# A change to a kernel

A Trainium2 kernel in raw Bass. Each change is traced through the code before it is run; then its result is given, and at the end why.

## The kernel

This version passes the check below.

~~~python
from contextlib import ExitStack
import concourse.bass as bass
from concourse import mybir
ALU = mybir.AluOpType
ACT = mybir.ActivationFunctionType
F32 = mybir.dt.float32
F32R = mybir.dt.float32r
I32 = mybir.dt.int32
U32 = mybir.dt.uint32
P = 128
BANK = 512
GROUPS = (4, 3, 3, 3) * 2
DMA = 16
def pair_rows(n_feat, first_row):
    def row(i, j):
        a, b = min(i, j % n_feat), max(i, j % n_feat)
        return first_row + a * n_feat - a * (a + 1) // 2 + b - a - 1
    near = [[row(i, i + 1 + 3 * q + t) for t in range(3)] for i in range(n_feat) for q in range(4)]
    far = [[row(n_feat // 3 * t + r, n_feat // 3 * t + r + 13) for t in range(3)] for r in range(n_feat // 3)]
    return near + far
def dlrm_program(nc, dense, indices, tables, bw0, bb0, bw1, bb1, bw2, bb2,
                 tw0, tb0, tw1, tb1, tw2, tb2, tw3, tb3, tw4, tb4, pair_row, table_ends, out):
    B, n_dense = dense.shape
    n_tab, vocab, emb = tables.shape
    CHUNKS = B // P
    NF = n_tab + 1
    n1, n2, n3, n4 = tw0.shape[1], tw1.shape[1], tw2.shape[1], tw3.shape[1]
    U0, U1 = bw0.shape[1], bw1.shape[1]
    K1, K2, K3 = n1 // P, n2 // P, n3 // P
    NG = len(GROUPS)
    FIRST = [sum(GROUPS[:g]) for g in range(NG)]
    ZS = 16
    ZR = P // ZS
    JA = 14
    PK = NF * (NF - 1) // 2 // 3
    JW = NF + 13
    assert (emb, NF, n1, n2, n3, n4) == (P, 27, 1024, 1024, 512, 256) and sum(GROUPS) == n_tab
    with ExitStack() as ctx:
        def sem(name):
            return ctx.enter_context(nc.semaphore(name))
        place = [(nc.sbuf_base + 31) // 32 * 32]
        def at(name, shape, dt, offset):
            return nc.alloc_sbuf_tensor_at(name, shape, dt, offset=offset)
        def new(name, shape, dt=F32):
            size = 4
            for n in shape[1:]:
                size *= n
            offset = place[0]
            place[0] += (size + 31) // 32 * 32
            return at(name, shape, dt, offset), offset
        def parts(name, shape):
            hi, hi_at = new(name + "_hi", shape, F32R)
            lo, lo_at = new(name + "_lo", shape, F32R)
            return hi, lo, at(name + "_raw", shape, F32, lo_at), hi_at, lo_at
        w1h, w1l, w1raw, _, _ = parts("w1", [PK, 3, n1])
        w2h, w2l, w2raw, _, _ = parts("w2", [P, K1, n2])
        w3h, w3l, w3raw, w3_at, _ = parts("w3", [P, K2, n3])
        w4h, w4l, w4raw, _, _ = parts("w4", [P, K3, n4])
        feat, _ = new("feat", [P, P, NF])
        rh, _ = new("pair_hi", [PK, 3, P], F32R)
        rl, _ = new("pair_lo", [PK, 3, P], F32R)
        rraw = rl[:, :, :].bitcast(F32)
        h1h, h1_at = new("h1_hi", [P, K1, P], F32R)
        h1l, h1l_at = new("h1_lo", [P, K1, P], F32R)
        h2h, h2_at = new("h2_hi", [P, K2, P], F32R)
        h2l, h2l_at = new("h2_lo", [P, K2, P], F32R)
        h3h, h3_at = new("h3_hi", [P, K3, P], F32R)
        h3l, _ = new("h3_lo", [P, K3, P], F32R)
        gat, _ = new("gathered", [P, n_tab, emb])
        zs, zs_at = new("gram", [P, JA, P])
        xpart, _ = new("xpart", [P, n1])
        sums, _ = new("sums", [P, n1])
        sums3, _ = new("sums3", [P, n3])
        b1, _ = new("b1", [P, n2])
        b2, _ = new("b2", [P, n3])
        b3, _ = new("b3", [P, n4])
        w5, _ = new("w5", [P, n4])
        b5, _ = new("b5", [P, 1])
        xT, _ = new("xT", [P, B])
        ident, _ = new("ident", [P, P])
        rows, _ = new("rows", [P, CHUNKS * n_tab], U32)
        prow, _ = new("prow", [PK, 3], U32)
        ends, _ = new("table_ends", [n_tab, 2])
        dotc, _ = new("dotc", [P, 1])
        logit, _ = new("logit", [P, CHUNKS])
        prob, _ = new("prob", [P, CHUNKS])
        assert place[0] <= nc.sbuf_usable_end, place[0] - nc.sbuf_usable_end
        w0h = at("w0_hi", [P, n1], F32R, h1_at)
        w0l = at("w0_lo", [P, n1], F32R, h1l_at)
        w0raw = at("w0_raw", [P, n1], F32, h1l_at)
        b0 = at("b0", [P, n1], F32, h2_at)
        xh = at("x_hi", [P, B], F32R, h2l_at)
        xl = at("x_lo", [P, B], F32R, h2l_at + 4 * B)
        stage2 = at("share_stage", [P, n1], F32, h3_at)
        idx_i = at("idx_i", [n_tab, B], I32, zs_at)
        idx_n = at("idx_n", [n_tab, B], F32, zs_at + 4 * B)
        idx_f = at("idx_f", [n_tab, B], F32, zs_at + 8 * B)
        early = [w3_at]
        def new_early(name, shape, dt=F32):
            size = 4
            for n in shape[1:]:
                size *= n
            early[0] += (size + 31) // 32 * 32
            return at(name, shape, dt, early[0] - (size + 31) // 32 * 32)
        bot0 = new_early("bot0", [P, U0 // P, B])
        bot1 = new_early("bot1", [P, U1 // P, B])
        bw0s = new_early("bw0s", [n_dense, U0])
        bw1s = new_early("bw1s", [P, U0 // P, U1])
        bw2s = new_early("bw2s", [P, U1 // P, emb])
        den = new_early("den", [P, CHUNKS * n_dense])
        denT = new_early("denT", [n_dense, B])
        brow = new_early("brow", [7, P])
        bcol = new_early("bcol", [P, 7])
        assert early[0] <= w3_at + 2 * 4 * K2 * n3
        feat_ps = [ctx.enter_context(nc.psum_tensor(f"feat_ps{i}", [P, BANK], F32)) for i in range(2)]
        gram_ps = [ctx.enter_context(nc.psum_tensor(f"gram_ps{i}", [P, BANK], F32)) for i in range(2)]
        sum_ps = [ctx.enter_context(nc.psum_tensor(f"sum_ps{i}", [P, BANK], F32)) for i in range(2)]
        turn_ps = [ctx.enter_context(nc.psum_tensor(f"turn_ps{i}", [P, BANK], F32)) for i in range(2)]
        early_ps = [sum_ps[0], sum_ps[1], gram_ps[0], gram_ps[1]]
        share_ps = [gram_ps if c == 1 else sum_ps for c in range(CHUNKS)]
        GRAM = NF * (JW + 1) * P
        gram_dram = nc.dram_tensor("gram_dram", (CHUNKS * GRAM,), F32, kind="Internal").ap()
        xpart_dram = nc.dram_tensor("xpart_dram", ((CHUNKS - 1) * P * n1,), F32, kind="Internal").ap()
        idx_in, den_in, bias_in = sem("idx_in"), sem("den_in"), sem("bias_in")
        bw0_in, bot_w_in = sem("bw0_in"), sem("bot_w_in")
        prow_in, b0_in, tail_in = sem("prow_in"), sem("b0_in"), sem("tail_in")
        w0_in, w4_in = sem("w0_in"), sem("w4_in")
        w1_in = [sem(f"w1_in{i}") for i in range(3)]
        w2_in = [sem(f"w2_in{i}") for i in range(K1 // 2)]
        w3_in = [sem(f"w3_in{i}") for i in range(K2 // 2)]
        w_hi, w_lo = sem("w_hi"), sem("w_lo")
        ident_step, ident_ready = sem("ident_step"), sem("ident_ready")
        chain = sem("vector_chain")
        late_rows = sem("late_rows_ready")
        early_turned, bcol_ready = sem("early_turned"), sem("bcol_ready")
        bot_full = sem("bot_full")
        bot_act, bot_dve = sem("bot_read_scalar"), sem("bot_read_vector")
        x_hi, x_raw, x_lo = sem("x_hi_ready"), sem("x_ready"), sem("x_lo_ready")
        xp_full = sem("xp_full")
        xp_stored = [sem(f"xp_stored{i}") for i in range(2)]
        xp_loaded = sem("xp_loaded")
        loaded = [sem(f"group_loaded{g}") for g in range(NG)]
        turned = sem("features_turned")
        feat_x, feat_even, feat_odd = sem("feat_x"), sem("feat_even"), sem("feat_odd")
        gram_done = sem("gram_done")
        gram_even, gram_odd = sem("gram_even"), sem("gram_odd")
        gram_stored, pair_loaded = sem("gram_stored"), sem("pair_loaded")
        pair_hi, pair_lo = sem("pair_hi_ready"), sem("pair_lo_ready")
        sum_full = [sem(f"sum_full{i}") for i in range(2)]
        third_full, fourth_full = sem("third_full"), sem("fourth_full")
        sum_read = [sem(f"sum_read{i}") for i in range(2)]
        third_read, fourth_read = sem("third_read"), sem("fourth_read")
        turn_full = [sem(f"turn_full{i}") for i in range(2)]
        turn_hi = [sem(f"turn_hi{i}") for i in range(2)]
        turn_lo = [sem(f"turn_lo{i}") for i in range(2)]
        dot_done, logit_done, prob_done, out_done = (
            sem("dot_done"), sem("logit_done"), sem("prob_done"), sem("out_done"))
        W0, W1, W2, W3, W4 = 0, 1, 4, 4 + K1, 4 + K1 + K2 // 2
        piece = [(w0h[:, :], w0l[:, :], w0raw[:, :], w0_in)]
        piece += [(w1h[:, t, :], w1l[:, t, :], w1raw[:, t, :], w1_in[t]) for t in range(3)]
        piece += [(w2h[:, k, :], w2l[:, k, :], w2raw[:, k, :], w2_in[k // 2]) for k in range(K1)]
        piece += [(w3h[:, k:k + 2, :], w3l[:, k:k + 2, :], w3raw[:, k:k + 2, :], w3_in[k // 2]) for k in range(0, K2, 2)]
        piece += [(w4h[:, :, :], w4l[:, :, :], w4raw[:, :, :], w4_in)]
        block = ctx.enter_context(nc.Block())
        @block.gpsimd
        def _(pool):
            pool.memset(ident[:, :], 0.0).then_inc(ident_step, 1)
            pool.wait_ge(ident_step, 1)
            pool.affine_select(out=ident[:, :], in_=ident[:, :], compare_op=ALU.not_equal, fill=1.0,
                               base=0, pattern=[[-1, P]], channel_multiplier=1).then_inc(ident_ready, 1)
            pool.wait_ge(prow_in, DMA)
            for t in range(3):
                pool.indirect_dma_start(
                    out=w1raw[:, t, :], out_offset=None, in_=tw0,
                    in_offset=bass.IndirectOffsetOnAxis(ap=prow[:, t:t + 1], axis=0),
                ).then_inc(w1_in[t], DMA)
            pool.wait_ge(turn_lo[0], 1)
            all_rows = tables.rearrange("t v e -> (t v) e")
            for c in range(CHUNKS):
                if c == 1:
                    pool.wait_ge(late_rows, 1)
                for g, size in enumerate(GROUPS):
                    if c > 0:
                        pool.wait_ge(turned, NG * (c - 1) + g + 1)
                    for k in range(FIRST[g], FIRST[g] + size):
                        col = c * n_tab + k
                        pool.indirect_dma_start(
                            out=gat[:, k, :], out_offset=None, in_=all_rows,
                            in_offset=bass.IndirectOffsetOnAxis(ap=rows[:, col:col + 1], axis=0),
                        ).then_inc(loaded[g], DMA)
        @block.sync
        def _(sp):
            sp.dma_start(idx_i[:, :], indices).then_inc(idx_in, DMA)
            sp.dma_start(ends[:, :], table_ends).then_inc(idx_in, DMA)
            sp.dma_start(prow[:, :], pair_row).then_inc(prow_in, DMA)
            sp.dma_start(den[:, :], dense.rearrange("(p c) k -> p (c k)", c=CHUNKS)).then_inc(den_in, DMA)
            sp.dma_start(bw0s[:, :], bw0).then_inc(bw0_in, DMA)
            sp.dma_start(brow[0:4, :], bb0.rearrange("(m p) -> m p", p=P)).then_inc(bias_in, DMA)
            sp.dma_start(brow[4:6, :], bb1.rearrange("(m p) -> m p", p=P)).then_inc(bias_in, DMA)
            sp.dma_start(brow[6:7, :], bb2.rearrange("(m p) -> m p", p=P)).then_inc(bias_in, DMA)
            sp.dma_start(bw1s[:, :, :], bw1.rearrange("(k p) n -> p k n", p=P)).then_inc(bot_w_in, DMA)
            sp.dma_start(bw2s[:, :, :], bw2.rearrange("(k p) n -> p k n", p=P)).then_inc(bot_w_in, DMA)
            sp.dma_start(w0raw[:, :], tw0[0:P, :]).then_inc(w0_in, DMA)
            sp.dma_start(b0[:, :], tb0.partition_broadcast(P)).then_inc(b0_in, DMA)
            w2_rows = tw1.rearrange("(k p) n -> p k n", p=P)
            w3_rows = tw2.rearrange("(k p) n -> p k n", p=P)
            def behind(g):
                sp.wait_ge(loaded[g], DMA * GROUPS[g])
            def load_w2(i):
                sp.dma_start(w2raw[:, 2 * i:2 * i + 2, :], w2_rows[:, 2 * i:2 * i + 2, :]).then_inc(w2_in[i], DMA)
            def load_w3(i):
                sp.dma_start(w3raw[:, 2 * i:2 * i + 2, :], w3_rows[:, 2 * i:2 * i + 2, :]).then_inc(w3_in[i], DMA)
            def store_share(c, stage, done):
                sp.wait_ge(sum_read[0], c + 1)
                sp.wait_ge(sum_read[1], c + 1)
                sp.dma_start(xpart_dram[(c - 1) * P * n1:c * P * n1].rearrange("(p n) -> p n", p=P),
                             stage[:, :]).then_inc(done, DMA)
            behind(0)
            load_w2(0)
            behind(1)
            load_w2(1)
            behind(3)
            load_w2(2)
            store_share(1, sums, xp_stored[0])
            behind(5)
            load_w2(3)
            behind(7)
            store_share(2, stage2, xp_stored[1])
            store_share(3, sums, xp_stored[0])
            sp.wait_ge(bot_full, 7)
            sp.wait_ge(x_hi, 1)
            sp.wait_ge(x_raw, 1)
            load_w3(0)
            load_w3(1)
            def pairs_through_dram(start, copied, stored):
                flat = gram_dram[bass.ds(start, GRAM)]
                by_row = flat[0:NF * JW * P].rearrange("(i j b) -> i j b", i=NF, j=JW)
                skewed = flat.rearrange("(i j b) -> i j b", i=NF, j=JW + 1)
                sp.wait_ge(gram_even, copied)
                sp.wait_ge(gram_odd, copied)
                sp.dma_start(by_row[:, JA:NF, :], zs[32:32 + NF, 0:NF - JA, :]).then_inc(gram_stored, DMA)
                sp.dma_start(by_row[0:13, 1:JA, :], zs[0:13, 1:JA, :]).then_inc(gram_stored, DMA)
                sp.dma_start(by_row[14:NF, NF:JW, :], zs[14:NF, 0:13, :]).then_inc(gram_stored, DMA)
                sp.wait_ge(gram_stored, stored)
                sp.dma_start(rraw[0:4 * NF, :, :].rearrange("p t b -> p (t b)"),
                             skewed[:, 1:13, :].rearrange("i (q t) b -> i q (t b)", q=4)).then_inc(pair_loaded, DMA)
                sp.dma_start(rraw[4 * NF:PK, :, :],
                             skewed[:, 13, :].rearrange("(t r) b -> r t b", t=3)).then_inc(pair_loaded, DMA)
            pairs_through_dram(0, ZR, 3 * DMA)
            load_w3(2)
            load_w3(3)
            sp.dma_start(b1[:, :], tb1.partition_broadcast(P)).then_inc(tail_in, DMA)
            sp.dma_start(w4raw[:, :, :], tw3.rearrange("(k p) n -> p k n", p=P)).then_inc(w4_in, DMA)
            sp.dma_start(b2[:, :], tb2.partition_broadcast(P)).then_inc(tail_in, DMA)
            sp.dma_start(b3[:, :], tb3.partition_broadcast(P)).then_inc(tail_in, DMA)
            sp.dma_start(w5[:, :], tw4.rearrange("n o -> (n o)").partition_broadcast(P)).then_inc(tail_in, DMA)
            sp.dma_start(b5[:, :], tb4.partition_broadcast(P)).then_inc(tail_in, DMA)
            sp.wait_ge(xp_stored[0], 2 * DMA)
            sp.wait_ge(xp_stored[1], DMA)
            with sp.Fori(0, CHUNKS - 1) as c:
                shared = sp.snap(2 * c + CHUNKS + 1)
                copied = sp.snap(ZR * c + 2 * ZR)
                stored = sp.snap(3 * DMA * c + 6 * DMA)
                xpart_at = sp.snap(c * (P * n1))
                gram_at = sp.snap((c + 1) * GRAM)
                sp.wait_ge(sum_read[0], shared)
                sp.wait_ge(sum_read[1], shared)
                sp.dma_start(xpart[:, :], xpart_dram[bass.ds(xpart_at, P * n1)].rearrange("(p n) -> p n", p=P)).then_inc(xp_loaded, DMA)
                pairs_through_dram(gram_at, copied, stored)
            sp.wait_ge(prob_done, 2)
            sp.dma_start(out.rearrange("(p c) o -> p (c o)", c=CHUNKS), prob[:, :]).then_inc(out_done, DMA)
            sp.wait_ge(out_done, DMA)
        @block.scalar
        def _(act):
            def cut(i):
                act.wait_ge(piece[i][3], DMA)
                act.activation(piece[i][0], piece[i][2], ACT.Copy).then_inc(w_hi, 1)
            def bottom_feature(c):
                act.wait_ge(gram_done, ZR * c)
                act.activation(feat[:, :, 0], xT[:, bass.ds(c * P, P)], ACT.Copy).then_inc(feat_x, 1)
            def features(c, g):
                n = GROUPS[g]
                act.wait_ge(turned, NG * c + g + 1)
                act.activation(feat[:, :, 1 + FIRST[g]:1 + FIRST[g] + n],
                               feat_ps[0][:, 0:n * P].rearrange("p (f b) -> p b f", f=n),
                               ACT.Copy).then_inc(feat_even, 1)
            def gram_out(c, cuts=()):
                act.wait_ge(gram_stored, 3 * DMA * c)
                for r in range(0, ZR, 2):
                    act.wait_ge(gram_done, ZR * c + r + 1)
                    table = gram_ps[0][0:NF, 0:ZS * NF].rearrange("p (s j) -> p j s", s=ZS)
                    act.activation(zs[0:NF, 0:JA, r * ZS:(r + 1) * ZS], table[:, 0:JA, :],
                                   ACT.Copy).then_inc(gram_even, 1)
                    act.activation(zs[32:32 + NF, 0:NF - JA, r * ZS:(r + 1) * ZS], table[:, JA:NF, :],
                                   ACT.Copy).then_inc(gram_even, 1)
                    for i in cuts[r // 2:r // 2 + 1]:
                        cut(i)
            def pairs(c):
                act.wait_ge(pair_loaded, 2 * DMA * (c + 1))
                act.activation(rh[:, :, :], rraw[:, :, :], ACT.Copy).then_inc(pair_hi, 1)
            def relu_hi(dst, half, count):
                act.wait_ge(turn_full[half], count)
                act.activation(dst, turn_ps[half][:, :].rearrange("p (k b) -> p k b", b=P),
                               ACT.Relu).then_inc(turn_hi[half], 1)
            def bottom_relu(n, dst):
                act.wait_ge(bot_full, n + 1)
                act.activation(dst, early_ps[n % 4][:, :], ACT.Relu, bias=bcol[:, n:n + 1]).then_inc(bot_act, 1)
            act.wait_ge(early_turned, 4)
            act.activation(bcol[:, :], feat_ps[0][:, 0:7], ACT.Copy).then_inc(bcol_ready, 1)
            act.wait_ge(bcol_ready, 1)
            bottom_relu(0, bot0[:, 0, :])
            bottom_relu(2, bot0[:, 2, :])
            cut(W0)
            bottom_relu(4, bot1[:, 0, :])
            for t in range(3):
                cut(W1 + t)
            act.wait_ge(bot_full, 7)
            act.activation(xh[:, :], early_ps[2][:, :], ACT.Relu, bias=bcol[:, 6:7]).then_inc(x_hi, 1)
            features(0, 0)
            act.wait_ge(x_raw, 1)
            act.activation(feat[:, :, 0], xT[:, 0:P], ACT.Copy).then_inc(feat_x, 1)
            cut(W2)
            features(0, 2)
            cut(W2 + 1)
            cut(W2 + 2)
            cut(W2 + 3)
            features(0, 4)
            cut(W2 + 4)
            cut(W2 + 5)
            features(0, 6)
            gram_out(0, (W2 + 6, W2 + 7))
            for i in range(2):
                cut(W3 + i)
            pairs(0)
            relu_hi(h1h[:, 0:4, :], 0, 1)
            relu_hi(h1h[:, 4:8, :], 1, 1)
            for i in (W3 + 2, W3 + 3, W4):
                cut(i)
            def second_out(c):
                relu_hi(h2h[:, 0:4, :], 0, 2 * c + 2)
                relu_hi(h2h[:, 4:8, :], 1, 3 * c + 2)
            with act.Fori(0, CHUNKS - 1) as c:
                bottom_feature(c + 1)
                for g in range(0, NG, 2):
                    features(c + 1, g)
                gram_out(c + 1)
                second_out(c)
                pairs(c + 1)
                relu_hi(h3h[:, :, :], 1, 3 * c + 3)
                relu_hi(h1h[:, 0:4, :], 0, 2 * c + 3)
                relu_hi(h1h[:, 4:8, :], 1, 3 * c + 4)
            second_out(CHUNKS - 1)
            relu_hi(h3h[:, :, :], 1, 3 * CHUNKS)
            for cols, chunks in ((slice(0, CHUNKS - 1), CHUNKS - 1), (slice(CHUNKS - 1, CHUNKS), CHUNKS)):
                act.wait_ge(logit_done, chunks)
                act.activation(prob[:, cols], logit[:, cols], ACT.Sigmoid, bias=b5[:, 0:1]).then_inc(prob_done, 1)
        @block.vector
        def _(dve):
            def cut(i):
                dve.wait_ge(w_hi, i + 1)
                dve.tensor_tensor(piece[i][1], piece[i][2], piece[i][0].bitcast(F32), ALU.subtract).then_inc(w_lo, 1)
            def features(c, g):
                n = GROUPS[g]
                dve.wait_ge(turned, NG * c + g + 1)
                dve.tensor_copy(feat[:, :, 1 + FIRST[g]:1 + FIRST[g] + n],
                                feat_ps[1][:, 0:n * P].rearrange("p (f b) -> p b f", f=n)).then_inc(feat_odd, 1)
            def gram_out(c, cuts=()):
                dve.wait_ge(gram_stored, 3 * DMA * c)
                for r in range(1, ZR, 2):
                    dve.wait_ge(gram_done, ZR * c + r + 1)
                    table = gram_ps[1][0:NF, 0:ZS * NF].rearrange("p (s j) -> p j s", s=ZS)
                    dve.tensor_copy(zs[0:NF, 0:JA, r * ZS:(r + 1) * ZS], table[:, 0:JA, :]).then_inc(gram_odd, 1)
                    dve.tensor_copy(zs[32:32 + NF, 0:NF - JA, r * ZS:(r + 1) * ZS],
                                    table[:, JA:NF, :]).then_inc(gram_odd, 1)
                    for i in cuts[r // 2:r // 2 + 1]:
                        cut(i)
            def pairs(c):
                dve.wait_ge(pair_hi, c + 1)
                dve.tensor_tensor(rl[:, :, :], rraw[:, :, :], rh[:, :, :].bitcast(F32), ALU.subtract).then_inc(pair_lo, 1)
            def add_bias(half, count, bias):
                dve.wait_ge(sum_full[half], count)
                dve.tensor_tensor(sums[:, half * BANK:(half + 1) * BANK], sum_ps[half][:, :], bias,
                                  ALU.add).then_inc(sum_read[half], 1)
            def relu_lo(dst, hi, half, count):
                dve.wait_ge(turn_hi[half], count)
                dve.scalar_tensor_tensor(out=dst, in0=turn_ps[half][:, :].rearrange("p (k b) -> p k b", b=P),
                                         scalar=0.0, in1=hi.bitcast(F32), op0=ALU.max,
                                         op1=ALU.subtract).then_inc(turn_lo[half], 1)
            def third_sums(c):
                dve.wait_ge(third_full, c + 1)
                dve.tensor_tensor(sums3[:, :], gram_ps[0][:, :], b2[:, :], ALU.add).then_inc(third_read, 1)
            def last_layer(c):
                dve.wait_ge(fourth_full, c + 1)
                dve.tensor_tensor(sums3[:, 0:n4], gram_ps[1][:, 0:n4], b3[:, :], ALU.add).then_inc(fourth_read, 1)
                dve.wait_ge(fourth_read, c + 1)
                last = isinstance(c, int)
                dot = logit[:, c:c + 1] if last else dotc[:, :]
                dve.scalar_tensor_tensor(out=sums3[:, n4:2 * n4], in0=sums3[:, 0:n4], scalar=0.0,
                                         in1=w5[:, :], op0=ALU.max, op1=ALU.mult,
                                         accum_out=dot).then_inc(logit_done if last else dot_done, 1)
                if last:
                    return
                dve.wait_ge(dot_done, c + 1)
                dve.tensor_copy(logit[:, bass.ds(c, 1)], dotc[:, :]).then_inc(logit_done, 1)
            steps = [0]
            def link(ins):
                steps[0] += 1
                ins.then_inc(chain, 1)
                dve.wait_ge(chain, steps[0])
            dve.wait_ge(idx_in, 2 * DMA)
            given, wrapped, row = (x[:, :].rearrange("f (p c) -> f c p", c=CHUNKS) for x in (idx_i, idx_n, idx_f))
            first_chunk, later_chunks = slice(0, 1), slice(1, CHUNKS)
            for cs in (first_chunk, later_chunks):
                link(dve.tensor_scalar(wrapped[:, cs, :], given[:, cs, :], 0.0, float(vocab), ALU.is_lt, ALU.mult))
                link(dve.scalar_tensor_tensor(out=row[:, cs, :], in0=wrapped[:, cs, :], scalar=ends[:, 0:1],
                                              in1=given[:, cs, :], op0=ALU.add, op1=ALU.add))
                link(dve.tensor_scalar(row[:, cs, :], row[:, cs, :], ends[:, 0:1], ends[:, 1:2], ALU.max, ALU.min))
                if cs == first_chunk:
                    dve.wait_ge(early_turned, 1)
                    dve.tensor_copy(rows[:, 0:n_tab], turn_ps[0][:, 0:n_tab]).then_inc(turn_lo[0], 1)
            dve.wait_ge(early_turned, 2)
            dve.tensor_copy(denT[:, :], turn_ps[1][0:n_dense, :]).then_inc(turn_lo[1], 1)
            dve.wait_ge(early_turned, 3)
            dve.tensor_copy(rows[:, n_tab:CHUNKS * n_tab],
                            gram_ps[1][:, 0:(CHUNKS - 1) * n_tab]).then_inc(late_rows, 1)
            dve.wait_ge(bcol_ready, 1)
            def bottom_relu(n, dst):
                dve.wait_ge(bot_full, n + 1)
                return dve.tensor_scalar(dst, early_ps[n % 4][:, :], bcol[:, n:n + 1], 0.0, ALU.add, ALU.max)
            bottom_relu(1, bot0[:, 1, :]).then_inc(bot_dve, 1)
            bottom_relu(3, bot0[:, 3, :]).then_inc(bot_dve, 1)
            cut(W0)
            bottom_relu(5, bot1[:, 1, :]).then_inc(bot_dve, 1)
            for t in range(3):
                cut(W1 + t)
            dve.wait_ge(x_hi, 1)
            bottom_relu(6, xT[:, :]).then_inc(x_raw, 1)
            dve.wait_ge(x_raw, 1)
            dve.tensor_tensor(xl[:, :], xT[:, :], xh[:, :].bitcast(F32), ALU.subtract).then_inc(x_lo, 1)
            features(0, 1)
            dve.wait_ge(b0_in, DMA)
            def share(c, stage):
                for half in range(2):
                    dve.wait_ge(xp_full, 2 * c + half + 1)
                    dve.tensor_tensor(stage[:, half * BANK:(half + 1) * BANK], share_ps[c][half][:, :],
                                      b0[:, half * BANK:(half + 1) * BANK], ALU.add).then_inc(sum_read[half], 1)
            share(0, xpart)
            share(1, sums)
            features(0, 3)
            cut(W2)
            cut(W2 + 1)
            share(2, stage2)
            features(0, 5)
            dve.wait_ge(xp_stored[0], DMA)
            share(3, sums)
            cut(W2 + 2)
            cut(W2 + 3)
            features(0, 7)
            cut(W2 + 4)
            gram_out(0, (W2 + 5, W2 + 6, W2 + 7))
            for i in range(2):
                cut(W3 + i)
            pairs(0)
            dve.wait_ge(xp_stored[0], 2 * DMA)
            dve.wait_ge(xp_stored[1], DMA)
            add_bias(0, 1, xpart[:, 0:BANK])
            add_bias(1, 1, xpart[:, BANK:2 * BANK])
            relu_lo(h1l[:, 0:4, :], h1h[:, 0:4, :], 0, 1)
            relu_lo(h1l[:, 4:8, :], h1h[:, 4:8, :], 1, 1)
            for i in (W3 + 2, W3 + 3, W4):
                cut(i)
            dve.wait_ge(tail_in, 5 * DMA)
            def second_out(c):
                relu_lo(h2l[:, 0:4, :], h2h[:, 0:4, :], 0, 2 * c + 2)
                add_bias(1, 2 * c + 2, b1[:, BANK:2 * BANK])
                relu_lo(h2l[:, 4:8, :], h2h[:, 4:8, :], 1, 3 * c + 2)
            with dve.Fori(0, CHUNKS - 1) as c:
                for g in range(1, NG, 2):
                    features(c + 1, g)
                add_bias(0, 2 * c + 2, b1[:, 0:BANK])
                gram_out(c + 1)
                second_out(c)
                pairs(c + 1)
                third_sums(c)
                dve.wait_ge(xp_loaded, DMA * (c + 1))
                add_bias(0, 2 * c + 3, xpart[:, 0:BANK])
                relu_lo(h3l[:, :, :], h3h[:, :, :], 1, 3 * c + 3)
                add_bias(1, 2 * c + 3, xpart[:, BANK:2 * BANK])
                relu_lo(h1l[:, 0:4, :], h1h[:, 0:4, :], 0, 2 * c + 3)
                last_layer(c)
                relu_lo(h1l[:, 4:8, :], h1h[:, 4:8, :], 1, 3 * c + 4)
            c = CHUNKS - 1
            add_bias(0, 2 * c + 2, b1[:, 0:BANK])
            second_out(c)
            third_sums(c)
            relu_lo(h3l[:, :, :], h3h[:, :, :], 1, 3 * c + 3)
            last_layer(c)
        @block.tensor
        def _(pe):
            def product(dst, left, right, first, last):
                pe.matmul(dst, left[0], right[0], start=first, stop=False)
                pe.matmul(dst, left[0], right[1], start=False, stop=False)
                return pe.matmul(dst, left[1], right[0], start=False, stop=last)
            def features(c, g):
                n = GROUPS[g]
                pe.wait_ge(loaded[g], DMA * n * (c + 1))
                if g % 2 == 0:
                    pe.wait_ge(feat_even, NG // 2 * c + g // 2)
                else:
                    pe.wait_ge(feat_odd, NG // 2 * c + g // 2)
                for k in range(n):
                    t = pe.transpose(feat_ps[g % 2][:, k * P:(k + 1) * P], gat[:, FIRST[g] + k, :], ident[:, :])
                t.then_inc(turned, 1)
            def gram(c):
                pe.wait_ge(feat_x, c + 1)
                pe.wait_ge(feat_even, NG // 2 * (c + 1))
                pe.wait_ge(feat_odd, NG // 2 * (c + 1))
                for r in range(ZR):
                    if r % 2 == 0:
                        pe.wait_ge(gram_even, 2 * (ZR // 2 * c + r // 2))
                    else:
                        pe.wait_ge(gram_odd, 2 * (ZR // 2 * c + r // 2))
                    for s in range(ZS):
                        sample = feat[:, r * ZS + s, :]
                        m = pe.matmul(gram_ps[r % 2][0:NF, s * NF:(s + 1) * NF], sample, sample, start=True, stop=True)
                    m.then_inc(gram_done, 1)
            def layer(dst, h, w, cols, tiles, count):
                for k in tiles:
                    m = product(dst, (h[0][:, k, :], h[1][:, k, :]), (w[0][:, k, cols], w[1][:, k, cols]),
                                k == 0, k == count - 1)
                return m
            halves = [slice(0, BANK), slice(BANK, 2 * BANK)]
            def first_layer(half, c=None):
                for t in range(3):
                    w = (w1h[:, t, halves[half]], w1l[:, t, halves[half]])
                    pe.matmul(sum_ps[half][:, :], rh[:, t, :], w[0], start=t == 0, stop=False)
                    pe.matmul(sum_ps[half][:, :], rh[:, t, :], w[1], start=False, stop=False)
                if c is not None:
                    pe.wait_ge(pair_lo, c + 1)
                for t in range(3):
                    m = pe.matmul(sum_ps[half][:, :], rl[:, t, :], w1h[:, t, halves[half]], start=False, stop=t == 2)
                m.then_inc(sum_full[half], 1)
            def second_layer(half, tiles):
                m = layer(sum_ps[half][:, :], (h1h, h1l), (w2h, w2l), halves[half], tiles, K1)
                if K1 - 1 in tiles:
                    m.then_inc(sum_full[half], 1)
            def turn(half, src, uses):
                pe.wait_ge(turn_lo[half], 1 + uses)
                for k in range(4):
                    t = pe.transpose(turn_ps[half][:, k * P:(k + 1) * P], src[:, k * P:(k + 1) * P], ident[:, :])
                t.then_inc(turn_full[half], 1)
            def first_and_last(c, before):
                pe.wait_ge(pair_hi, c + 1)
                first_layer(0, c)
                if before is not None:
                    pe.wait_ge(third_read, before + 1)
                    turn(1, sums3[:, :], 3 * before + 2)
                first_layer(1)
                pe.wait_ge(sum_read[0], CHUNKS + 2 * c + 1)
                turn(0, sums[:, 0:BANK], 2 * c)
                if before is not None:
                    fourth_layer(before)
                pe.wait_ge(sum_read[1], CHUNKS + 2 * c + 1)
                turn(1, sums[:, BANK:2 * BANK], 3 * c)
            def fourth_layer(c):
                pe.wait_ge(turn_lo[1], 1 + 3 * c + 3)
                pe.wait_ge(w_lo, W4 + 1)
                layer(gram_ps[1][:, 0:n4], (h3h, h3l), (w4h, w4l), slice(0, n4), range(K3), K3).then_inc(fourth_full, 1)
            def second_and_third(c, nxt):
                pe.wait_ge(turn_lo[0], 1 + 2 * c + 1)
                for k in range(K1):
                    if k == 4:
                        pe.wait_ge(turn_lo[1], 1 + 3 * c + 1)
                    second_layer(0, range(k, k + 1))
                    if nxt is not None and k % 2 == 0:
                        features(nxt, k)
                        features(nxt, k + 1)
                if nxt is not None:
                    gram(nxt)
                    pe.wait_ge(sum_read[0], CHUNKS + 2 * c + 2)
                    turn(0, sums[:, 0:BANK], 2 * c + 1)
                    second_layer(1, range(8))
                else:
                    second_layer(1, range(4))
                    pe.wait_ge(sum_read[0], CHUNKS + 2 * c + 2)
                    turn(0, sums[:, 0:BANK], 2 * c + 1)
                    second_layer(1, range(4, 8))
                pe.wait_ge(w_lo, W3 + 4)
                pe.wait_ge(gram_even, ZR * (c + 1 if nxt is None else c + 2))
                pe.wait_ge(turn_lo[0], 1 + 2 * c + 2)
                third = (gram_ps[0][:, :], (h2h, h2l), (w3h, w3l), slice(0, n3))
                layer(*third, range(2), K2)
                pe.wait_ge(sum_read[1], CHUNKS + 2 * c + 2)
                turn(1, sums[:, BANK:2 * BANK], 3 * c + 1)
                layer(*third, range(2, 4), K2)
                pe.wait_ge(turn_lo[1], 1 + 3 * c + 2)
                layer(*third, range(4, 8), K2).then_inc(third_full, 1)
            def keep_warm(n):
                for _ in range(n):
                    pe.transpose(feat_ps[1][:, 0:P], ident[:, :], ident[:, :])
            pe.wait_ge(ident_ready, 1)
            keep_warm(12)
            pe.wait_ge(chain, 3)
            by_chunk = idx_f[:, :].rearrange("f (p c) -> f c p", c=CHUNKS)
            pe.transpose(turn_ps[0][:, 0:n_tab], by_chunk[:, 0, :], ident[0:n_tab, 0:n_tab]).then_inc(early_turned, 1)
            pe.wait_ge(den_in, DMA)
            for c in range(CHUNKS):
                t = pe.transpose(turn_ps[1][0:n_dense, c * P:(c + 1) * P], den[:, c * n_dense:(c + 1) * n_dense],
                                 ident[:, :])
            t.then_inc(early_turned, 1)
            keep_warm(5)
            pe.wait_ge(chain, 6)
            for c in range(1, CHUNKS):
                t = pe.transpose(gram_ps[1][:, (c - 1) * n_tab:c * n_tab], by_chunk[:, c, :], ident[0:n_tab, 0:n_tab])
            t.then_inc(early_turned, 1)
            pe.wait_ge(bias_in, 3 * DMA)
            pe.transpose(feat_ps[0][:, 0:7], brow[:, :], ident[0:7, 0:7]).then_inc(early_turned, 1)
            pe.wait_ge(turn_lo[1], 1)
            pe.wait_ge(bw0_in, DMA)
            for n in range(4):
                if n == 3:
                    pe.wait_ge(late_rows, 1)
                pe.matmul(early_ps[n][:, :], bw0s[:, n * P:(n + 1) * P], denT[:, :], start=True,
                          stop=True).then_inc(bot_full, 1)
            pe.wait_ge(bot_w_in, 2 * DMA)
            pe.wait_ge(bot_act, 2)
            pe.wait_ge(bot_dve, 2)
            for n in range(2):
                for k in range(4):
                    m = pe.matmul(early_ps[n][:, :], bw1s[:, k, n * P:(n + 1) * P], bot0[:, k, :],
                                  start=k == 0, stop=k == 3)
                m.then_inc(bot_full, 1)
            pe.wait_ge(bot_act, 3)
            pe.wait_ge(bot_dve, 3)
            for k in range(2):
                m = pe.matmul(early_ps[2][:, :], bw2s[:, k, :], bot1[:, k, :], start=k == 0, stop=k == 1)
            m.then_inc(bot_full, 1)
            pe.wait_ge(bcol_ready, 1)
            features(0, 0)
            features(0, 1)
            def share(c):
                if c >= 2:
                    for half in range(2):
                        pe.wait_ge(sum_read[half], 1 if c == 2 else 3)
                x = (xh[:, c * P:(c + 1) * P], xl[:, c * P:(c + 1) * P])
                for half in range(2):
                    product(share_ps[c][half][:, :], x, (w0h[:, halves[half]], w0l[:, halves[half]]),
                            True, True).then_inc(xp_full, 1)
            pe.wait_ge(w_lo, W0 + 1)
            pe.wait_ge(x_lo, 1)
            share(0)
            features(0, 2)
            share(1)
            features(0, 3)
            features(0, 4)
            share(2)
            features(0, 5)
            share(3)
            features(0, 6)
            features(0, 7)
            for half in range(2):
                pe.wait_ge(sum_read[half], 2)
            gram(0)
            keep_warm(44)
            pe.wait_ge(w_lo, W1 + 3)
            for half in range(2):
                pe.wait_ge(sum_read[half], CHUNKS)
            first_and_last(0, None)
            pe.wait_ge(w_lo, W2 + K1)
            with pe.Fori(0, CHUNKS - 1) as c:
                second_and_third(c, c + 1)
                first_and_last(c + 1, c)
            second_and_third(CHUNKS - 1, None)
            pe.wait_ge(third_read, CHUNKS)
            turn(1, sums3[:, :], 3 * CHUNKS - 1)
            fourth_layer(CHUNKS - 1)
_INS = ["r_dense", "r_indices"] + ["L0_rec_" + n for n in (
    "emb_tables", "bw0", "bb0", "bw1", "bb1", "bw2", "bb2", "tw0", "tb0", "tw1", "tb1", "tw2", "tb2",
    "tw3", "tb3", "tw4", "tb4")]
def kernel(**inputs):
    import numpy as np
    import concourse.bacc as bacc
    from concourse.bass_utils import run_bass_kernel_spmd
    nc = bacc.Bacc("TRN2", target_bir_lowering=False, num_devices=1)
    arrays, args = {}, []
    def give(name, a):
        arrays[name] = a
        args.append(nc.dram_tensor(name, a.shape, mybir.dt.from_np(a.dtype), kind="ExternalInput").ap())
    for name in _INS:
        give(f"in_{name}", np.ascontiguousarray(inputs[name]))
    n_tab, vocab, emb = inputs["L0_rec_emb_tables"].shape
    give("pair_row", np.array(pair_rows(n_tab + 1, emb), np.uint32))
    first_rows = np.arange(n_tab, dtype=np.float32) * vocab
    give("table_ends", np.stack([first_rows, first_rows + vocab - 1], axis=1))
    batch = inputs["r_dense"].shape[0]
    args.append(nc.dram_tensor("out_0", (batch, 1), F32, kind="ExternalOutput").ap())
    dlrm_program(nc, *args)
    r = run_bass_kernel_spmd(nc, [arrays], core_ids=[0])
    return r.results[0]["out_0"]
~~~

## The check

Each version is built for the chip and then run in the instruction-level simulator with its race detector on. The run must end, and the outputs must be finite and agree with the reference within bounds. A version can fail by a data race, a semaphore race, a deadlock, NaN or inf, wrong values, a read of memory that it has not written, or a refusal by the build. The simulator fills memory that was never written with NaN and refuses most reads of bytes that still belong to an earlier tile.

## Change 1, to the kernel above

~~~diff
--- before.py
+++ after.py
@@ -111,6 +111,7 @@
         denT = new_early("denT", [n_dense, B])
         brow = new_early("brow", [7, P])
         bcol = new_early("bcol", [P, 7])
+        stage3 = new_early("share_stage3", [P, n1])
         assert early[0] <= w3_at + 2 * 4 * K2 * n3
         feat_ps = [ctx.enter_context(nc.psum_tensor(f"feat_ps{i}", [P, BANK], F32)) for i in range(2)]
         gram_ps = [ctx.enter_context(nc.psum_tensor(f"gram_ps{i}", [P, BANK], F32)) for i in range(2)]
@@ -137,7 +138,7 @@
         bot_act, bot_dve = sem("bot_read_scalar"), sem("bot_read_vector")
         x_hi, x_raw, x_lo = sem("x_hi_ready"), sem("x_ready"), sem("x_lo_ready")
         xp_full = sem("xp_full")
-        xp_stored = [sem(f"xp_stored{i}") for i in range(2)]
+        xp_stored = sem("xp_stored")
         xp_loaded = sem("xp_loaded")
         loaded = [sem(f"group_loaded{g}") for g in range(NG)]
         turned = sem("features_turned")
@@ -210,29 +211,26 @@
                 sp.dma_start(w2raw[:, 2 * i:2 * i + 2, :], w2_rows[:, 2 * i:2 * i + 2, :]).then_inc(w2_in[i], DMA)
             def load_w3(i):
                 sp.dma_start(w3raw[:, 2 * i:2 * i + 2, :], w3_rows[:, 2 * i:2 * i + 2, :]).then_inc(w3_in[i], DMA)
-            def store_share(c, stage, done):
+            def store_share(c, stage):
                 sp.wait_ge(sum_read[0], c + 1)
                 sp.wait_ge(sum_read[1], c + 1)
                 sp.dma_start(xpart_dram[(c - 1) * P * n1:c * P * n1].rearrange("(p n) -> p n", p=P),
-                             stage[:, :]).then_inc(done, DMA)
+                             stage[:, :]).then_inc(xp_stored, DMA)
             behind(0)
             load_w2(0)
             behind(1)
             load_w2(1)
             behind(3)
             load_w2(2)
-            store_share(1, sums, xp_stored[0])
-            behind(5)
+            store_share(1, sums)
+            behind(7)
             load_w2(3)
-            behind(7)
-            store_share(2, stage2, xp_stored[1])
-            store_share(3, sums, xp_stored[0])
+            store_share(2, stage2)
             sp.wait_ge(bot_full, 7)
             sp.wait_ge(x_hi, 1)
             sp.wait_ge(x_raw, 1)
             load_w3(0)
-            load_w3(1)
-            def pairs_through_dram(start, copied, stored):
+            def pairs_through_dram(start, copied, stored, meanwhile=None):
                 flat = gram_dram[bass.ds(start, GRAM)]
                 by_row = flat[0:NF * JW * P].rearrange("(i j b) -> i j b", i=NF, j=JW)
                 skewed = flat.rearrange("(i j b) -> i j b", i=NF, j=JW + 1)
@@ -241,13 +239,17 @@
                 sp.dma_start(by_row[:, JA:NF, :], zs[32:32 + NF, 0:NF - JA, :]).then_inc(gram_stored, DMA)
                 sp.dma_start(by_row[0:13, 1:JA, :], zs[0:13, 1:JA, :]).then_inc(gram_stored, DMA)
                 sp.dma_start(by_row[14:NF, NF:JW, :], zs[14:NF, 0:13, :]).then_inc(gram_stored, DMA)
+                if meanwhile is not None:
+                    meanwhile()
                 sp.wait_ge(gram_stored, stored)
                 sp.dma_start(rraw[0:4 * NF, :, :].rearrange("p t b -> p (t b)"),
                              skewed[:, 1:13, :].rearrange("i (q t) b -> i q (t b)", q=4)).then_inc(pair_loaded, DMA)
                 sp.dma_start(rraw[4 * NF:PK, :, :],
                              skewed[:, 13, :].rearrange("(t r) b -> r t b", t=3)).then_inc(pair_loaded, DMA)
-            pairs_through_dram(0, ZR, 3 * DMA)
+            pairs_through_dram(0, ZR, 3 * DMA, lambda: load_w3(1))
+            store_share(3, stage3)
             load_w3(2)
+            sp.wait_ge(xp_stored, (CHUNKS - 1) * DMA)
             load_w3(3)
             sp.dma_start(b1[:, :], tb1.partition_broadcast(P)).then_inc(tail_in, DMA)
             sp.dma_start(w4raw[:, :, :], tw3.rearrange("(k p) n -> p k n", p=P)).then_inc(w4_in, DMA)
@@ -255,8 +257,6 @@
             sp.dma_start(b3[:, :], tb3.partition_broadcast(P)).then_inc(tail_in, DMA)
             sp.dma_start(w5[:, :], tw4.rearrange("n o -> (n o)").partition_broadcast(P)).then_inc(tail_in, DMA)
             sp.dma_start(b5[:, :], tb4.partition_broadcast(P)).then_inc(tail_in, DMA)
-            sp.wait_ge(xp_stored[0], 2 * DMA)
-            sp.wait_ge(xp_stored[1], DMA)
             with sp.Fori(0, CHUNKS - 1) as c:
                 shared = sp.snap(2 * c + CHUNKS + 1)
                 copied = sp.snap(ZR * c + 2 * ZR)
@@ -430,9 +430,10 @@
             bottom_relu(1, bot0[:, 1, :]).then_inc(bot_dve, 1)
             bottom_relu(3, bot0[:, 3, :]).then_inc(bot_dve, 1)
             cut(W0)
+            cut(W1)
             bottom_relu(5, bot1[:, 1, :]).then_inc(bot_dve, 1)
-            for t in range(3):
-                cut(W1 + t)
+            cut(W1 + 1)
+            cut(W1 + 2)
             dve.wait_ge(x_hi, 1)
             bottom_relu(6, xT[:, :]).then_inc(x_raw, 1)
             dve.wait_ge(x_raw, 1)
@@ -446,23 +447,21 @@
                                       b0[:, half * BANK:(half + 1) * BANK], ALU.add).then_inc(sum_read[half], 1)
             share(0, xpart)
             share(1, sums)
+            cut(W2)
             features(0, 3)
-            cut(W2)
-            cut(W2 + 1)
             share(2, stage2)
             features(0, 5)
-            dve.wait_ge(xp_stored[0], DMA)
-            share(3, sums)
+            share(3, stage3)
+            cut(W2 + 1)
             cut(W2 + 2)
+            features(0, 7)
             cut(W2 + 3)
-            features(0, 7)
             cut(W2 + 4)
             gram_out(0, (W2 + 5, W2 + 6, W2 + 7))
             for i in range(2):
                 cut(W3 + i)
             pairs(0)
-            dve.wait_ge(xp_stored[0], 2 * DMA)
-            dve.wait_ge(xp_stored[1], DMA)
+            dve.wait_ge(xp_stored, (CHUNKS - 1) * DMA)
             add_bias(0, 1, xpart[:, 0:BANK])
             add_bias(1, 1, xpart[:, BANK:2 * BANK])
             relu_lo(h1l[:, 0:4, :], h1h[:, 0:4, :], 0, 1)
@@ -572,9 +571,9 @@
                     if k == 4:
                         pe.wait_ge(turn_lo[1], 1 + 3 * c + 1)
                     second_layer(0, range(k, k + 1))
-                    if nxt is not None and k % 2 == 0:
-                        features(nxt, k)
-                        features(nxt, k + 1)
+                    if nxt is not None and 3 <= k < 7:
+                        features(nxt, 2 * (k - 3))
+                        features(nxt, 2 * (k - 3) + 1)
                 if nxt is not None:
                     gram(nxt)
                     pe.wait_ge(sum_read[0], CHUNKS + 2 * c + 2)
@@ -622,6 +621,7 @@
                     pe.wait_ge(late_rows, 1)
                 pe.matmul(early_ps[n][:, :], bw0s[:, n * P:(n + 1) * P], denT[:, :], start=True,
                           stop=True).then_inc(bot_full, 1)
+            keep_warm(9)
             pe.wait_ge(bot_w_in, 2 * DMA)
             pe.wait_ge(bot_act, 2)
             pe.wait_ge(bot_dve, 2)
@@ -652,10 +652,11 @@
             features(0, 2)
             share(1)
             features(0, 3)
+            share(2)
             features(0, 4)
-            share(2)
             features(0, 5)
             share(3)
+            keep_warm(10)
             features(0, 6)
             features(0, 7)
             for half in range(2):
~~~

### Trace

1. Hunks in the diff's order.
- `stage3 = new_early("share_stage3", [P, n1])`: 4096 B per partition, placed over the w3 pair.
- `xp_stored` goes from two semaphores to one, counted to 48.
- SP: `behind(5)` goes and `load_w2(3)` follows `behind(7)`. `load_w3(1)` moves into `meanwhile`. `store_share(3, stage3)` follows the pair transfer, then come `load_w3(2)`, a wait for 48, and `load_w3(3)`. The two waits before SP's loop go.
- Vector: `cut(W1)` moves before `bottom_relu(5)`, the W2 cuts are regrouped, `share(3)` writes `stage3`, and its `xp_stored[0]` wait goes.
- PE: next-chunk features run at k = 3..6. `keep_warm(9)` is added after the first bottom layer. `share(2)` comes before `features(0, 4)`. `keep_warm(10)` comes after `share(3)`.

2. Sizes for the new buffer. `brow[0:4]`, `brow[4:6]` give U0 = 512 and U1 = 256. The bottom matmul fills a 512-column bank, so B = 512 and CHUNKS = 4. Byte offsets from `w3_at`:
- bot0 0..8192
- bot1 ..12288
- bw0s ..14336
- bw1s ..18432
- bw2s ..19456
- den, which takes 16 * n_dense bytes. With 13 dense features that is 208, padded to 224, ending at 19680.
- denT ..21728
- brow ..22240
- bcol ..22272
- stage3 22272..26368

The assert limit is 32768, so the build accepts the space. If n_dense were as large as 128, stage3 would start at 24096.

3. Which w3 pieces lie on those bytes? `w3raw` is the lo half, at offset 16384, with 2048 B per k. `load_w3(i)` therefore writes 16384 + 4096*i onward:
- i=0: 16384..20480
- i=1: 20480..24576
- i=2: 24576..28672
- i=3: 28672..32768

Stage3 overlaps piece 1 in 22272..24576 and piece 2 in 24576..26368. Piece 3, the only one held behind the new wait, does not touch it.

4. Is `load_w3(1)` ordered with the accesses of stage3? The vector engine writes stage3 in `share(3, stage3)`, before `gram_out(0)`. SP waits `gram_odd` >= 8 before `meanwhile()`, so the load follows that write. The store that reads stage3 comes later: `store_share(3, stage3)` waits only for `sum_read` >= 4, already met. Between them SP waits only on `gram_stored`, and nothing on SP waits for `w3_in[1]`. The load's write and the store's read share bytes with no order between them. The Trainium skill's DMA page says two DMAs through one engine or queue are not ordered; only a completion semaphore orders them. If the load lands first, the share of chunk 3 is stored with w3 weights in columns 0 to 575.

5. `load_w3(2)` follows the store at once, with the wait for 48 placed after it. It writes 24576..26368 of stage3 while the store may still be reading. That is a second unordered pair.

6. Does `keep_warm(10)` keep clear of feat_ps[1]? It runs `pe.transpose(feat_ps[1][:, 0:P], ident...)`. The last real content of that bank is `features(0, 5)`, three transposes in columns 0..384, which raise `turned` to 6. The reader is the vector engine's `features(0, 5)` copy, which raises `feat_odd` to 3. PE next waits in `share(3)` for `sum_read[half]` >= 3. The third increments come from the vector engine's `share(2, stage2)`, which stands just before that copy. After those increments PE issues six matmuls and then ten transposes, with no wait for `feat_odd` >= 3; the first such wait is in `features(0, 7)`. The copy of feat_ps[1] and the identity transposes into it are therefore unordered. The PSUM page of the Trainium skill names simultaneous access by two engines to one bank and quadrant as a collision. Feature values could also become identity values. This hazard comes earlier in the run than those of steps 4 and 5.

7. Is `keep_warm(9)` the same? Before it, feat_ps[1] held only warm-up output that nobody reads, and bcol's source is feat_ps[0]. The first real use, `features(0, 1)`, follows on the same PE queue, and matmuls complete in program order. This one is clean.

8. Could the merged semaphore be met early? SP and the vector engine both wait for 48, the total of three stores, so the wait holds only when all have landed. `sums` is rewritten by `add_bias(0, 1, ...)` after that wait. Store 2 reads stage2 over h3, which is not written before the loop.

9. Do the cuts deadlock? `cut(W1)` needs `w_hi` 2. The scalar engine reaches it after `bottom_relu(4)`, which needs `bot_full` 5, and PE gives that after `bot_act` 2 and `bot_dve` 2, both earlier. `cut(W2)` needs `w_hi` 5, given after `features(0, 0)` and the first w2 load. The order of `w_lo` increments is unchanged. `load_w2(3)` needs only the gathers of group 7, whose loading waits on nothing of the vector engine's w2 work.

10. Does the shifted loop stall? At k = 3, 4, 5, 6 PE issues features 0..7 in pairs. At k = 4 it waits for `turn_lo[1]` = 3c+2, which the vector engine gives at the end of the preceding part, before its next features. All eight groups precede `gram(nxt)`. No cycle appears.

11. `share(2)` ahead of `features(0, 4)` waits for `sum_read` >= 1, given by the vector engine's `share(0)`. The vector engine's `features(0, 3)` has `turned` = 4 by then. This closes too.

12. Weighing. The build and the progress of the program look sound. Three pairs of accesses found above lack an order on every schedule: the vector copy of feat_ps[1] against `keep_warm(10)`, then stage3's store against `load_w3(1)` and `load_w3(2)`. Wrong values could follow, but the race detector should speak first. The forecast is a data race, most likely at feat_ps[1].

Verdict before the run: it fails with a data race (chance of passing: 2 in 100).

### Result

The version failed with a data race.

~~~text
PsumBankConflict: PSUM bank conflict (core 0): PE WRITE(feat_ps1) and the earlier DVE READ(feat_ps1) both use PSUM bank 1, partitions 0-31, and nothing orders them: the earlier instruction is DVE instruction #28 and engine PE is only synchronized with DVE instructions through #27.
Prior Instruction I-801 : DVE TensorCopy wait:S[features_turned]>=6 out=[dt.float32@feat_61_set+18:[[3456, 128], [27, 128], [1, 3]]] in=[dt.float32@feat_ps1_set:[[512, 128], [1, 128], [128, 3]]]  update:S[feat_odd]++1
Current Instruction I-1093 :  PE Matmult out=[dt.float32@feat_ps1_set:[[512, 128], [1, 128]]] in=[dt.float32@ident_81_set:[[128, 128], [1, 128]], dt.float32@ident_81_set:[[128, 128], [1, 128]]] start_tensor_calc=True stop_tensor_calc=True is_transpose=True tile_size=(128, 128) tile_position=(0, 0) 
~~~

## Trying a fix

Step 6 found it: I-1093 is a `keep_warm(10)` transpose into feat_ps1 (bank 1); I-801, DVE #28, is the copy raising `feat_odd` to 3, while PE knows only #27. PE needs that count first. Steps 4 and 5's stage3 overlaps are mended by moving it to piece 3.

~~~diff
--- before.py
+++ after.py
@@ -112,6 +112,7 @@
         brow = new_early("brow", [7, P])
         bcol = new_early("bcol", [P, 7])
-        stage3 = new_early("share_stage3", [P, n1])
-        assert early[0] <= w3_at + 2 * 4 * K2 * n3
+        stage3_at = w3_at + 2 * 4 * K2 * n3 - 4 * n1
+        assert early[0] <= stage3_at
+        stage3 = at("share_stage3", [P, n1], F32, stage3_at)
         feat_ps = [ctx.enter_context(nc.psum_tensor(f"feat_ps{i}", [P, BANK], F32)) for i in range(2)]
         gram_ps = [ctx.enter_context(nc.psum_tensor(f"gram_ps{i}", [P, BANK], F32)) for i in range(2)]
@@ -657,4 +658,5 @@
             features(0, 5)
             share(3)
+            pe.wait_ge(feat_odd, 3)
             keep_warm(10)
             features(0, 6)
~~~

The vector engine gives `feat_odd` 3 before its `share(3, stage3)`, with `turned` already 6, so PE's new wait should end. `stage3` now takes 28672..32768, exactly piece 3, whose load follows the wait for 48; loads 1 and 2 stay below it. The early buffers end near 22272, so the stricter assert holds. All three `xp_stored` increments are counted. The remaining risk is a hidden fault in the moved cuts or the shifted loop, which looks small. Chance of passing: 90 in 100.

The patched version passed the check.

The pass confirms that both edits together are free of race and deadlock in this check; the patched version was not run on a chip. The patch cures the fault and undoes no part of the change. It gives up an overlap: `features(0, 6)`, which fills the other feature bank, now also waits for the copy. Pointing `keep_warm(10)` at an idle PSUM bank would avoid that. The `stage3` edit was never run alone, so its need rests on the code.

## Why change 1 failed

The rule is order between two engines on one PSUM bank. The Trainium skill's PSUM page adds that both on one bank and quadrant at once raise `PSUM_COLLISION` and spoil reads. In the passing kernel `keep_warm` calls 12 and 5 ran before the bank held data, and 44 ran after `gram(0)`, which waits for all the odd copies.

On the chip the result can be wrong when the copy runs late, by collision or by identity values in columns 0 to 127.

The trace in hindsight. Step 6 decided it. One clause of step 9 is too strong: it says `load_w2(3)` needs only the gathers of group 7, but SP must first pass `store_share(1, sums)`, which waits for `sum_read` >= 2. The vector engine's `share(1, sums)` gives that before `cut(W2)`, so step 9's conclusion stands. Steps 5 and 12 are too firm about the pair of the store and `load_w3(2)`: within one ring of one DMA engine a later packet's write comes after an earlier packet's read, so that pair lacks an order only where its packets lie on different engines. The pair of step 4 has the load first, and a read after an earlier write is not ordered even within one ring.

The result does not show the pairs of steps 4 and 5, since the check stopped earlier. The patched version has neither: `stage3` lies on piece 3, which is loaded after `sp.wait_ge(xp_stored, (CHUNKS - 1) * DMA)`. The 13 dense features of step 2 were an assumption, since no shape is printed; the overlap with pieces 1 and 2 would change its bounds at 128 but not vanish.

To carry over. When a filler PE write is added between real uses of a PSUM bank, find the bank's last reader and check that a wait already passed on PE covers that very read, by counting it or something ordered after it, and not only the instruction before it. When a staging buffer shares bytes with a later load, check that every piece whose bytes it covers is loaded behind the store's completion wait.
